# A change to a kernel

A Trainium2 kernel in raw Bass. Each change is traced through the code before it is run; then its result is given, and at the end why.

## The inputs

The reference program's inputs, by name, type and shape:

~~~text
L0_attn_x: float32 [2, 1024, 512]
L0_attn_w_qkv: float32 [512, 768]
L0_attn_w_o: float32 [512, 512]
L0_ffn_W_up: float32 [512, 512]
L0_ffn_gate_w: float32 [4, 512]
L0_ffn_expert_bias: float32 [4]
L0_ffn_lora_A: float32 [4, 8, 512]
L0_ffn_lora_B: float32 [4, 512, 8]
L1_attn_Wq: float32 [512, 512]
L1_attn_Wk: float32 [128, 512]
L1_attn_Wv: float32 [128, 512]
L1_attn_Wo: float32 [512, 512]
L1_ffn_gate_q: int32 [1792, 512]
L1_ffn_gate_absmax: float32 [14336]
L1_ffn_up_q: int32 [1792, 512]
L1_ffn_up_absmax: float32 [14336]
L1_ffn_down_q: int32 [512, 1792]
L1_ffn_down_absmax: float32 [14336]
~~~

## The kernel

This version passes the check below. Parts that the changes do not touch are left out, as marked.

~~~python
from contextlib import ExitStack
import concourse.bass as bass
from concourse import mybir
F32 = mybir.dt.float32
BF16 = mybir.dt.bfloat16
I32 = mybir.dt.int32
ALU = mybir.AluOpType
ACT = mybir.ActivationFunctionType
AX = mybir.AxisListType
P = 128
T = 2048
D = 512
KC = D // P
NT = T // P
SEQ = 1024
NB = SEQ // P
H, KV, HD = 32, 8, 16
HALF = HD // 2
QK = (H + KV) * HD
QKV = QK + KV * HD
# ... lines 21 to 26 left out
WAVES = 32
NEG = -1.0e30
TAKEN = -3.0e38
NTILE = 2 * NB
SCOL = [P * j * (j + 1) // 2 for j in range(NB + 1)]
TB = 4
TW = T // TB
DQ = M // 4
# ... lines 35 to 47 stand in the diff
    ctx = ExitStack()
    with ctx:
        sems = {}
        def sem(name):
            if name not in sems:
                sems[name] = ctx.enter_context(nc.semaphore(name))
            return sems[name]
        def sb(c, name, shape, dt=F32):
            return c.enter_context(nc.sbuf_tensor(name, shape, dt))
        resid = sb(ctx, "resid", [P, NT, D])
        identf = sb(ctx, "identf", [P, P])
        identb = sb(ctx, "identb", [P, P], BF16)
        fold = sb(ctx, "fold", [P, HD])
        causalf = sb(ctx, "causalf", [P, P])
        causalb = sb(ctx, "causalb", [P, P], BF16)
        banks = ctx.enter_context(nc.psum_tensor("banks", [P, 8, 512], F32))
        def stand_alone(eng):
            eng.wait_ge(sem("started"), 1)
        def credit_dma(eng, *names):
            for n in names:
                eng.sem_inc(sem(n), ONE_DMA)
        def credit(eng, l, *names):
            for n in names:
                eng.sem_inc(sem(f"{n}_{l}"), CREDIT)
# ... lines 72 to 77 left out
        def token_tile(i):
            return resid[:, bass.ds(i, 1), :].rearrange("p a n -> p (a n)")
        def over_tiles(eng, body):
            for seq in range(2):
                with eng.Fori(0, NB // 2 - seq) as t:
                    for k in range(2):
                        body(t * 2 + (k + seq * NB), t * 2 + k, seq, k, False)
# ... lines 85 to 92 left out
        def project_buffers(c, l):
            b = {}
            for k in range(2):
                if l == 0:
                    b["xin", k] = sb(c, f"xin{k}", [P, D])
                b["xn", k] = sb(c, f"xn{l}{k}", [P, D])
                b["xT", k] = sb(c, f"xT{l}{k}", [P, KC, P])
                b["st", k] = sb(c, f"st{l}{k}", [P, 6])
                b["mv", k] = sb(c, f"mv{l}{k}", [P, 2])
                b["sd", k] = sb(c, f"sd{l}{k}", [P, 1])
                b["rs", k] = sb(c, f"rs{l}{k}", [P, 1])
                b["r", k] = sb(c, f"r{l}{k}", [P, QK])
                b["parts", k] = sb(c, f"parts{l}{k}", [P, 3, RB, P], BF16)
                b["v", k] = sb(c, f"v{l}{k}", [P, KV * HD])
                b["zm", k] = sb(c, f"zm{l}{k}", [P, NE * NR])
                b["zT", k] = sb(c, f"zT{l}{k}", [NE * NR, P])
            for n in range(4):
                b["t", n] = sb(c, f"rope_t{l}{n}", [P, H + KV, HALF])
            b["d1"] = sb(c, f"d1{l}", [P, RB, P])
            b["wqkv"] = sb(c, f"wqkv{l}", [P, KC, QKV])
            b["cos"] = sb(c, f"cos{l}", [P, NB, HALF])
            b["sin"] = sb(c, f"sin{l}", [P, NB, HALF])
            b["eps"] = sb(c, f"eps{l}", [P, 1])
            if l == 0:
                b["wup"] = sb(c, "wup", [P, KC, D])
                b["gl"] = sb(c, "gl", [P, KC, NE + NE * NR])
                b["lb"] = sb(c, "lb", [NE * NR, D])
                b["bias"] = sb(c, "bias", [P, NE])
                b["rank"] = sb(c, "rank", [P, NE])
                for n in ("lg", "eq", "key", "oh"):
                    b[n] = sb(c, n, [P, NE])
                for n in ("mx", "mk"):
                    b[n] = sb(c, n, [P, 1])
            return b
        QKV_PS = banks[:, 0:2, :].rearrange("p a n -> p (a n)")
        UP_PS = banks[:, 2, :]
        TX_PS = banks[:, 3, :].rearrange("p (c n) -> p c n", c=KC)
        TR_PS = banks[:, 4:6, :].rearrange("p a n -> p (a n)")[:, 0:QK].rearrange("p (c n) -> p c n", c=RB)
        GL_PS = banks[:, 6, 0:NE + NE * NR]
# ... lines 132 to 136 left out
        def project_sync(eng, l, b, wqkv):
            def s(n):
                return sem(f"{n}_{l}")
# ... lines 140 to 151 left out
            for dst, src in loads:
                eng.dma_start(dst, src).then_inc(s("weights_in"), 16)
            def body(i, pos, seq, k, last):
                eng.wait_ge(sem(f"parts_ready_{l}"), CREDIT + i + 1)
                stand_alone(eng)
                for part in range(3):
                    dst = qkT[l][part, seq].rearrange("(c p) t -> p c t", p=P)
                    eng.dma_start(dst[:, :, bass.ts(pos, P)], b["parts", k][:, part]).then_inc(s(f"stored{k}"), 16)
# ... lines 160 to 164 left out
                eng.dma_start(v_d[l][seq][bass.ts(pos, P), :], b["v", k][:, :]).then_inc(s(f"stored{k}"), 16)
                if l == 1:
                    eng.dma_start(xT_d[:, :, bass.ts(i, P)], b["xT", k][:, :, :]).then_inc(s(f"stored{k}"), 16)
                elif not (isinstance(i, int)):
                    eng.wait_ge(sem("x_used_0"), CREDIT + i + 1)
                    stand_alone(eng)
                    eng.dma_start(b["xin", k][:, :], x[bass.ts(i + 2, P), :]).then_inc(s(f"x_in{k}"), 16)
            over_tiles(eng, body)
            for k in range(2):
                eng.wait_ge(sem(f"stored{k}_{l}"), ONE_DMA + slot_stores(l, NT + k, k))
        def project_tensor(pe, l, b):
            def transpose_x(i, k):
                pe.wait_ge(sem(f"xn_ready_{l}"), CREDIT + i + 1)
                for c in range(KC):
                    mm = nc.tensor.transpose(TX_PS[:, c, :], b["xn", k][:, c * P:(c + 1) * P], identf[:, :])
                mm.then_inc(sem(f"x_transposed_{l}"), 1)
# ... lines 181 to 183 left out
            def body(i, pos, seq, k, last):
                pe.wait_ge(sem(f"xT_ready_{l}"), CREDIT + i + 1)
                pe.wait_ge(sem(f"qkv_free_{l}"), CREDIT + i)
                for lo, hi in ((0, 512), (512, QKV)):
                    for c in range(KC):
                        mm = nc.tensor.matmul(QKV_PS[:, lo:hi], b["xT", k][:, c, :], b["wqkv"][:, c, lo:hi],
                                              start=(c == 0), stop=(c == KC - 1))
                mm.then_inc(sem(f"qkv_done_{l}"), 1)
                if l == 0:
# ... lines 193 to 196 left out
                    for c in range(KC):
                        mm = nc.tensor.matmul(GL_PS, b["xT", k][:, c, :], b["gl"][:, c, :],
                                              start=(c == 0), stop=(c == KC - 1))
                    mm.then_inc(sem("gl_done_0"), 1)
# ... lines 201 to 204 left out
                for c in range(RB):
                    mm = nc.tensor.transpose(TR_PS[:, c, :], b["r", k][:, c * P:(c + 1) * P], identf[:, :])
                mm.then_inc(sem(f"r_transposed_{l}"), 1)
                if l == 0:
                    pe.wait_ge(sem("zm_ready_0"), CREDIT + i + 1)
                    nc.tensor.transpose(ZT_PS, b["zm", k][:, :], identf[:, :]).then_inc(sem("z_transposed_0"), 1)
# ... lines 211 to 214 left out
        def project_scalar(act, l, b):
# ... lines 216 to 219 left out
            def copy_x(i, k):
                act.wait_ge(sem(f"x_transposed_{l}"), CREDIT + i + 1)
                nc.scalar.activation(b["xT", k][:, :, :], TX_PS, ACT.Copy).then_inc(sem(f"xT_ready_{l}"), 1)
# ... lines 223 to 226 left out
            def body(i, pos, seq, k, last):
                if not last:
                    head(i + 1, 1 - k)
                    act.wait_ge(sem(f"qkv_done_{l}" if l else "gl_done_0"), CREDIT + i)
                    if l:
                        act.wait_ge(sem(f"stored{1 - k}_1"), ONE_DMA + slot_stores(l, i + 1, 1 - k))
                    copy_x(i + 1, 1 - k)
                act.wait_ge(sem(f"r_transposed_{l}"), CREDIT + i + 1)
                act.wait_ge(sem(f"stored{k}_{l}"), ONE_DMA + slot_stores(l, i, k))
                nc.scalar.activation(b["parts", k][:, 0], TR_PS, ACT.Copy).then_inc(sem(f"part1_ready_{l}"), 1)
                if l == 0:
                    act.wait_ge(sem("z_transposed_0"), CREDIT + i + 1)
                    nc.scalar.activation(b["zT", k][:, :], ZT_PS, ACT.Copy).then_inc(sem("zT_ready_0"), 1)
            over_tiles(act, body)
        def project_vector(v, l, b):
# ... lines 242 to 257 left out
            def norm(i, k):
                if l == 0:
                    src = b["xin", k][:, :]
                    v.wait_ge(sem(f"x_in{k}_0"), (i - k) * 8 + 16)
                else:
                    src = token_tile(i)
# ... lines 264 to 317 left out
                dve.tensor_copy(b["parts", k][:, 1], b["d1"][:, :, :])
                v.drain()
                dve.tensor_tensor(b["parts", k][:, 2], b["d1"][:, :, :], b["parts", k][:, 1], ALU.subtract)
# ... lines 321 to 367 left out
        def attend_buffers(c, l):
            b = {}
            for k in range(2):
                b["K", k] = sb(c, f"K{l}{k}", [P, SEQ], BF16)
                b["Q", k] = sb(c, f"Q{l}{k}", [P, 2, SEQ], BF16)
                b["V", k] = sb(c, f"V{l}{k}", [P, NB, 32])
                b["O", k] = sb(c, f"O{l}{k}", [P, NB, 2 * HD])
                b["OT", k] = sb(c, f"OT{l}{k}", [P, 4, P])
                b["sum", k] = sb(c, f"sum{l}{k}", [P, 2, NB])
                b["rsum", k] = sb(c, f"rsum{l}{k}", [P, 2, NB])
                b["PT", k] = sb(c, f"PT{l}{k}", [P, NB, P])
                b["nmax", k] = sb(c, f"nmax{l}{k}", [P, 2, NB])
                b["P", k] = sb(c, f"P{l}{k}", [P, SEQ])
            b["zeroV"] = sb(c, f"zeroV{l}", [P, 32])
            if l == 1:
                for k in range(2):
                    b["S", k] = sb(c, f"S{k}", [P, 2, SCOL[NB]])
                    for n in STATE:
                        b[n, k] = sb(c, f"{n}{k}", [P, 2, NB])
                    b["junk", k] = sb(c, f"junk{k}", [P, SEQ], BF16)
                for n in [f"{e}{n}" for e in "pv" for n in range(1, 9)] + ["theta", "half", "minus", "cols"]:
                    b[n] = sb(c, n, [P, 2, NB])
                for k in range(3):
                    b["Y", k] = sb(c, f"Y{k}", [P, SEQ])
                b["E"] = sb(c, "E", [P, SCOL[NB]])
                b["top8"] = sb(c, "top8", [P, 2, NB, 8])
                b["pick"] = sb(c, "pick", [P, 2, NB, 8])
                b["iota8"] = sb(c, "iota8", [P, 8])
                b["after"] = sb(c, "after", [P, 2, NB, 8])
                b["settled"] = sb(c, "settled", [P, 2, NB])
                b["open"] = sb(c, "open", [P, 32])
                b["openT"] = sb(c, "openT", [P, 32])
                b["row"] = sb(c, "row", [P, 1])
                b["any"] = sb(c, "any", [1, 1], I32)
                b["quant"] = sb(c, "quant", [P, NB])
                b["kappa"] = sb(c, "kappa", [P, NB])
            return b
# ... lines 405 to 412 left out
        OT_PS = banks[:, 6, :].rearrange("p (a q) -> p a q", a=4)
        OQ_PS = banks[:, 7, 0:4 * HD].rearrange("p (a d) -> p a d", a=4)
# ... lines 415 to 417 left out
        def attend_sync(eng, l, b):
            def s(n):
                return sem(f"{n}_{l}")
            credit_dma(eng, f"o_out0_{l}", f"o_out1_{l}")
            if l == 1:
                eng.dma_start(b["quant"][:, :], quantile).then_inc(sem("tables_in"), 16)
                eng.dma_start(b["kappa"][:, :], kappa).then_inc(sem("tables_in"), 16)
            with eng.Fori(0, 2) as q:
                with eng.Fori(0, KV) as g:
                    for k in range(2):
                        w = (q * KV + g) * 2 + k
                        eng.wait_ge(sem(f"s_done_{l}"), CREDIT + (w - 1) * NTILE)
                        stand_alone(eng)
                        for part in range(3):
                            rows = qkT[l][part][bass.ds(q, 1)].rearrange("a r t -> (a r) t")
                            kr = rows[bass.ds(g * HD + H * HD, HD), :]
                            qr = rows[bass.ds(g * 4 * HD + k * 2 * HD, 2 * HD), :].rearrange("(h d) t -> d h t", d=HD)
                            for rep in range(3 if part < 2 else 2):
                                at = (3 * part + rep) * HD
                                eng.dma_start(b["Q", k][at:at + HD, :, :], qr).then_inc(s(f"qk_in{k}"), 16)
                                at = (part + 3 * rep) * HD
                                eng.dma_start(b["K", k][at:at + HD, :], kr).then_inc(s(f"qk_in{k}"), 16)
                        eng.wait_ge(sem(f"value_done_{l}"), CREDIT + (w - 1) * NTILE)
                        stand_alone(eng)
                        vr = v_d[l][bass.ds(q, 1)].rearrange("a (c p) d -> (a p) c d", p=P)
                        eng.dma_start(b["V", k][:, :, 0:HD], vr[:, :, bass.ds(g * HD, HD)]).then_inc(s(f"v_in{k}"), 16)
            for k in range(2):
                eng.wait_ge(sem(f"o_out{k}_{l}"), ONE_DMA + 16 * WAVES // 2)
        def attend_tensor(pe, l, b):
            def scores(n, k, w):
                r, j = divmod(n, NB)
                if n == 0:
                    pe.wait_ge(sem(f"qk_in{k}_{l}"), (w - k + 2) * 128)
                ps = s_ps(n)
                pe.wait_ge(sem(("p_ready_0", "s_stored_1")[l]), CREDIT + w * NTILE + (n - 1))
                for lo in range(0, width(j), 512):
                    hi = min(lo + 512, width(j))
                    nc.tensor.matmul(ps[:, lo:hi], b["Q", k][:, r, j * P:(j + 1) * P], b["K", k][:, lo:hi],
                                     start=True, stop=(hi != width(j)))
                nc.tensor.matmul(ps[:, j * P:(j + 1) * P], identb[:, :], causalb[:, :],
                                 start=False, stop=True).then_inc(sem(f"s_done_{l}"), 1)
# ... lines 459 to 466 left out
                        mm = nc.tensor.transpose(pt_ps(m)[:, c, :], b["P", n % 2][:, at:at + P], identf[:, :])
                    mm.then_inc(sem(f"turned_{l}"), 1)
            def values(n, k, w):
                j = n % NB
                if n == 0:
                    pe.wait_ge(sem(f"v_in{k}_{l}"), (w - k + 2) * 8)
                pe.wait_ge(sem(f"pt_used0_{l}"), CREDIT + w * (PT_WAVE // 2) + (PT_AT[n + 1] + 1) // 2)
                pe.wait_ge(sem(f"pt_used1_{l}"), CREDIT + w * (PT_WAVE // 2) + PT_AT[n + 1] // 2)
                if n % 4 == 0:
                    pe.wait_ge(sem(f"ot_copied_{l}"), CREDIT + w * 4 + n // 4)
                for g in range(j + 1, 4):
                    nc.tensor.matmul(OT_PS[32 * g:32 * g + 32, j % 4, :], b["zeroV"][:, :], b["PT", n % 2][:, 0, :],
                                     start=True, stop=True)
                for c in range(j + 1):
                    g = c % 4
                    mm = nc.tensor.matmul(OT_PS[32 * g:32 * g + 32, j % 4, :], b["V", k][:, c, :],
                                          b["PT", n % 2][:, c, :], start=(c < 4), stop=(c + 4 > j))
                mm.then_inc(sem(f"value_done_{l}"), 1)
            def rows(m, w):
                pe.wait_ge(sem(f"ot_copied_{l}"), CREDIT + w * 4 + (m + 1))
                pe.wait_ge(sem(f"oq_read_{l}"), CREDIT + w * 4 + m)
                for a in range(4):
                    mm = nc.tensor.matmul(OQ_PS[:, a, :], b["OT", m % 2][:, a, :], fold[:, :], start=True, stop=True)
                mm.then_inc(sem(f"rows_done_{l}"), 1)
# ... lines 491 to 523 left out
            copy(b["PT", n % 2][:, 4 * h:4 * h + blocks, :], pt_ps(m)[:, 0:blocks, :]).then_inc(
                sem(f"pt_used{m % 2}_{l}"), 1)
        def attend_scalar(act, l, b):
# ... lines 527 to 531 left out
                copy(b["OT", m % 2][:, :, :], OT_PS).then_inc(sem(f"ot_copied_{l}"), 1)
            def store(k, w):
                act.wait_ge(sem(f"o_ready_{l}"), CREDIT + w * 4 + 4)
                act.dma_start(o_d[l][bass.ds(w, 1)].rearrange("a (c p) d -> (a p) c d", p=P),
                              b["O", k][:, :, :]).then_inc(sem(f"o_out{k}_{l}"), 16)
# ... lines 537 to 541 left out
                nc.scalar.activation(b["P", n % 2][:, 0:width(j)], s_ps(n)[:, 0:width(j)], ACT.Exp,
                                     bias=b["nmax", k][:, r, j:j + 1],
                                     accum_out=b["sum", k][:, r, j:j + 1]).then_inc(sem("p_ready_0"), 1)
# ... lines 545 to 563 left out
            def one(k, w, p, r, j, func, cols, result, bias):
# ... lines 565 to 567 left out
                more = {"bias": bias} if bias is not None else {}
# ... lines 569 to 632 left out
        def bracket(eng, e, b, tmp, k, rs, signed):
            target = TOP - 3.5
            up, down, dlo, dclo, dhi, dchi, move, step = (b[f"{tmp}{n}"][:, rs, 1:NB] for n in range(1, 9))
            c = {n: b[n, k][:, rs, 1:NB] for n in STATE}
            ts, tt = e.tensor_scalar, e.tensor_tensor
# ... lines 638 to 660 left out
            both, span, counts, off, ahead = up, dlo, dclo, dhi, dchi
# ... lines 662 to 710 left out
        def attend_gpsimd(pool, b, dw):
# ... lines 712 to 721 left out
            def wave(w, k):
                for r in range(2):
                    rs = slice(r, r + 1)
# ... lines 725 to 756 left out
        def attend_vector(v, l, b):
            dve = nc.vector
            def out_rows(m, k, w):
                r, j0 = (4 * m) // NB, (4 * m) % NB
                v.wait_ge(sem(f"rows_done_{l}"), CREDIT + w * 4 + (m + 1))
                if l == 0:
                    v.wait_ge(sem("p_ready_0"), CREDIT + w * NTILE + (4 * m + 4))
                dve.reciprocal(b["rsum", k][:, r, j0:j0 + 4], b["sum", k][:, r, j0:j0 + 4])
                v.drain()
                if m == 0:
                    v.wait_ge(sem(f"o_out{k}_{l}"), ONE_DMA + (w - k) * 8)
                dve.tensor_tensor(b["O", k][:, j0:j0 + 4, r * HD:(r + 1) * HD], OQ_PS,
                                  b["rsum", k][:, r, j0:j0 + 4].rearrange("p (a o) -> p a o", o=1).to_broadcast([P, 4, HD]),
                                  ALU.mult)
# ... lines 771 to 775 left out
            if l == 0:
                credit(v, l, "max_ready", "oq_read", "o_ready", "pt_used0")
                v.drain().then_inc(sem("att_consts_0"), 1)
                def maxes(n, k, w):
                    r, j = divmod(n, NB)
                    v.wait_ge(sem("s_done_0"), CREDIT + w * NTILE + (n + 1))
# ... lines 782 to 832 left out
            def choose(k):
                c = {n: b[n, k][:, :, 1:NB] for n in STATE}
                u1, u2, u3, u4 = (b[f"v{n}"][:, :, 1:NB] for n in range(1, 5))
                pick, top, after = b["pick"], b["top8"], b["after"]
# ... lines 837 to 914 left out
            def products(k, w, left):
                for n in range(NTILE):
# ... lines 917 to 921 left out
                    dve.scalar_tensor_tensor(b["P", n % 2][:, 0:width(j)], b["S", k][:, r, x:x + width(j)],
                                             b["theta"][:, r, j:j + 1], b["E"][:, x:x + width(j)],
                                             ALU.is_ge, ALU.mult,
                                             accum_out=b["sum", k][:, r, j:j + 1]).then_inc(sem("p_ready_1"), 1)
                    if left == 2 and n > 0:
# ... lines 927 to 930 left out
                if left == 2:
                    v.wait_ge(sem("p_ready_1"), CREDIT + w * NTILE + NTILE)
                    store_scores(NTILE - 1, k, w + 2)
            def wave1(w, k, left):
# ... lines 935 to 938 left out
                products(k, w, left)
                out_rows(3, k, w)
                if left == 2:
                    end_store(k)
            for w in range(2):
                for n in range(NTILE):
# ... lines 945 to 950 stand in the diff
                b["o", k] = sb(c, f"o{l}{k}", [P, D])
                b["oT", k] = sb(c, f"oT{l}{k}", [P, KC, P])
                b["res", k] = sb(c, f"res{l}{k}", [P, D])
            b["wo"] = sb(c, f"wo{l}", [P, KC, D])
            return b
        def ot_bank(k):
            return banks[:, k, :].rearrange("p (c n) -> p c n", c=KC)
        def output_sync(eng, l, b, wo):
            if l == 1:
# ... lines 960 to 967 stand in the diff
                    eng.wait_ge(sem("y_added_1"), CREDIT + i + 1)
                    stand_alone(eng)
                    eng.dma_start(out[bass.ts(i, P), :], b["res", k][:, :]).then_inc(sem(f"out{k}"), 16)
            for k in range(2):
                load(k, 0, k)
            for seq in range(2):
                with eng.Fori(0, NB // 2 - 1) as t:
                    for k in range(2):
                        i = t * 2 + (k + seq * NB)
                        eng.wait_ge(sem(f"o_turned_{l}"), CREDIT + i + 1)
                        stand_alone(eng)
                        load(t * 2 + k + 2, seq, k)
                        store(i, k)
                for k in range(2):
                    i = (seq + 1) * NB - 2 + k
                    if seq == 0:
                        eng.wait_ge(sem(f"o_turned_{l}"), CREDIT + i + 1)
                        load(k, 1, k)
                    store(i, k)
            if l == 1:
                for k in range(2):
                    eng.wait_ge(sem(f"out{k}"), ONE_DMA + 16 * NT // 2)
        def output_tensor(pe, l, b):
            def turn(i, k):
                pe.wait_ge(sem(f"o_in{k}_{l}"), (i - k) * 8 + 16)
                pe.wait_ge(sem(f"oT_ready_{l}"), CREDIT + i - 1)
                for c in range(KC):
                    mm = nc.tensor.transpose(ot_bank(k)[:, c, :], b["o", k][:, c * P:(c + 1) * P], identf[:, :])
                mm.then_inc(sem(f"o_turned_{l}"), 1)
            credit(pe, l, "o_turned", "y_done")
            pe.wait_ge(sem(f"wo_in_{l}"), 16)
            turn(0, 0)
            def body(i, pos, seq, k, last):
                if not last:
# ... lines 1002 to 1004 left out
                for c in range(KC):
                    mm = nc.tensor.matmul(banks[:, 2 + k, :], b["oT", k][:, c, :], b["wo"][:, c, :],
                                          start=(c == 0), stop=(c == KC - 1))
                mm.then_inc(sem(f"y_done_{l}"), 1)
            over_tiles(pe, body)
        def output_scalar(act, l, b):
            credit(act, l, "oT_ready")
            def body(i, pos, seq, k, last):
                act.wait_ge(sem(f"o_turned_{l}"), CREDIT + i + 1)
                act.wait_ge(sem(f"y_done_{l}"), CREDIT + i - 1)
                nc.scalar.activation(b["oT", k][:, :, :], ot_bank(k), ACT.Copy).then_inc(sem(f"oT_ready_{l}"), 1)
            over_tiles(act, body)
        def output_vector(v, l, b):
            credit(v, l, "y_added")
            def body(i, pos, seq, k, last):
                v.wait_ge(sem(f"y_done_{l}"), CREDIT + i + 1)
                if l == 1:
                    v.wait_ge(sem(f"out{k}"), ONE_DMA + (i - k) * 8)
                dst = b["res", k][:, :] if l else token_tile(i)
# ... lines 1024 to 1050 left out
        def ffn_tensor(pe, b):
            credit(pe, "f", "gu_done", "down_done")
            with pe.Fori(0, TB // 2) as t:
                for k in range(2):
                    tb = t * 2 + k
                    pe.wait_ge(sem(f"ffx_in{k}"), t * 16 + 16)
                    for m in range(MC):
                        pe.wait_ge(sem(f"w_in{m // 2}"), 16 * 2)
                        pe.wait_ge(sem("h_ready_f"), CREDIT + tb * MC + (m - 1))
                        for u in range(2):
                            for c in range(KC):
                                mm = nc.tensor.matmul(banks[:, 2 * u + m % 2, :], b["w"][:, u, c, m * P:(m + 1) * P],
                                                      b["x", k][:, c, :], start=(c == 0), stop=(c == KC - 1))
                        mm.then_inc(sem("gu_done_f"), 1)
                    pe.wait_ge(sem("wd_in"), 16)
                    pe.wait_ge(sem("h_ready_f"), CREDIT + (tb + 1) * MC)
                    for a in range(TW // P):
                        pe.wait_ge(sem("down_added_f"), CREDIT + tb * (TW // P) + (a - 3))
                        for m in range(MC):
                            mm = nc.tensor.matmul(banks[:, 4 + a, :], b["h"][:, m, a * P:(a + 1) * P], b["wd"][:, m, :],
                                                  start=(m == 0), stop=(m == MC - 1))
                        mm.then_inc(sem("down_done_f"), 1)
        def ffn_scalar(act, b):
            credit(act, "f", "sil_ready")
            with act.Fori(0, TB) as tb:
                for m in range(MC):
                    act.wait_ge(sem("gu_done_f"), CREDIT + tb * MC + (m + 1))
                    act.wait_ge(sem("h_ready_f"), CREDIT + tb * MC + (m - 1))
                    nc.scalar.activation(b["sil", m % 2][:, :], banks[:, m % 2, :], ACT.Silu).then_inc(sem("sil_ready_f"), 1)
        def ffn_vector(v, b):
            dve = nc.vector
            credit(v, "f", "h_ready", "down_added")
            with v.Fori(0, TB) as tb:
                for m in range(MC):
                    v.wait_ge(sem("sil_ready_f"), CREDIT + tb * MC + (m + 1))
                    v.wait_ge(sem("down_done_f"), CREDIT + tb * (TW // P))
                    dve.tensor_tensor(b["h"][:, m, :], banks[:, 2 + m % 2, :], b["sil", m % 2][:, :],
                                      ALU.mult).then_inc(sem("h_ready_f"), 1)
                for a in range(TW // P):
                    i = tb * (TW // P) + a
                    v.wait_ge(sem("down_done_f"), CREDIT + i + 1)
                    dve.tensor_tensor(token_tile(i), banks[:, 4 + a, :], token_tile(i), ALU.add).then_inc(
# ... lines 1093 to 1097 left out
        dq_ctx = ExitStack()
        dq = {}
        for k in range(2):
            dq["q", k] = sb(dq_ctx, f"dq_q{k}", [P, DQ], I32)
            dq["am", k] = sb(dq_ctx, f"dq_am{k}", [P, DQ])
            dq["res", k] = sb(dq_ctx, f"dq_res{k}", [P, DQ])
        for n in ("sign", "mag", "acc"):
            dq[n] = sb(dq_ctx, f"dq_{n}", [P, DQ])
# ... lines 1106 to 1114 stand in the diff
            with ExitStack() as c:
                bufs["output", l] = output_buffers(c, l)
            if l == 0:
                dq_ctx.close()
        block = ctx.enter_context(nc.Block())
        @block.sync
        def _(sp):
            sp.sem_inc(sem("started"), 1)
# ... lines 1123 to 1129 stand in the diff
                barrier(sp, 4 * l + 3)
                output_sync(sp, l, bufs["output", l], wo)
                barrier(sp, 4 * l + 4)
        @block.tensor
        def _(pe):
# ... lines 1135 to 1141 stand in the diff
                barrier(pe, 4 * l + 3)
                output_tensor(pe, l, bufs["output", l])
                barrier(pe, 4 * l + 4)
        @block.scalar
        def _(act):
# ... lines 1147 to 1153 stand in the diff
                barrier(act, 4 * l + 3)
                output_scalar(act, l, bufs["output", l])
                barrier(act, 4 * l + 4)
        @block.vector
        def _(v):
# ... lines 1159 to 1165 stand in the diff
                barrier(v, 4 * l + 3)
                output_vector(v, l, bufs["output", l])
                barrier(v, 4 * l + 4)
        @block.gpsimd
        def _(pool):
            dequantise_gate_up(pool, dq)
# ... lines 1172 to 1177 left out
            attend_gpsimd(pool, bufs["attend", 1], dw)
# ... lines 1179 to 1184 left out
def shape_constants():
    import numpy as np
    from math import erf, exp, pi
    inv = (np.float32(1.0) / np.float32(10000.0) ** (np.arange(0, HD, 2, dtype=np.float32) / np.float32(HD))).astype(np.float32)
    angle = np.arange(SEQ, dtype=np.float32)[:, None] * inv[None, :]
    cos, sin = (np.float32(0.5) * f(angle).astype(np.float32) for f in (np.cos, np.sin))
    def normal_quantile(q):
        lo, hi = -10.0, 10.0
        for _ in range(60):
            mid = (lo + hi) / 2
            if 0.5 + 0.5 * erf(mid / 2 ** 0.5) < q:
                lo = mid
            else:
                hi = mid
        return lo
# ... lines 1200 to 1208 left out
    at = np.vander(np.arange(8) - 3.5, 8)
# ... lines 1210 to 1244 left out
~~~

## The check

Each version is built for the chip and then run in the instruction-level simulator with its race detector on. The run must end, and the outputs must be finite and agree with the reference within bounds. A version can fail by a data race, a semaphore race, a deadlock, NaN or inf, wrong values, a read of memory that it has not written, or a refusal by the build. The simulator fills memory that was never written with NaN and refuses most reads of bytes that still belong to an earlier tile.

## Change 1, to the kernel above

~~~diff
--- before.py
+++ after.py
@@ -35,13 +35,38 @@
 CREDIT = 64
 ONE_DMA = 16
 DOWN_EARLY = 5
+UNITS = 2 * KV
+STEPS = [(p, c) for p in range(NB // 2) for c in range(2 * p + 2)]
+NSTEP = len(STEPS)
+LAST_STEP = [max(s for s, (q, _) in enumerate(STEPS) if q == p) for p in range(NB // 2)]
+def max_chunks():
+    halves = [[], []]
+    for j in range(NB):
+        for lo in range(0, P * (j + 1), 512):
+            wide = min(512, P * (j + 1) - lo)
+            together = min(4, 512 // wide)
+            for h in range(0, 4, together):
+                halves[j // 4].append((j, lo, wide, tuple(range(h, h + together))))
+    return halves
+CHUNKS = max_chunks()
+NCHUNK = len(CHUNKS[0]) + len(CHUNKS[1])
+FIRST_AT, LAST_AT = 2, 17
+def chunk_steps():
+    cost = [wide * len(heads) + 128 for _, _, wide, heads in CHUNKS[0] + CHUNKS[1]]
+    at = [FIRST_AT + (LAST_AT - FIRST_AT + 1) * sum(cost[:n]) // sum(cost) for n in range(NCHUNK)]
+    return [[n for n in range(NCHUNK) if at[n] == step] for step in range(NSTEP + 1)]
+CHUNKS_AT = chunk_steps()
+PARTS_AT = [next(s for s in range(NSTEP) if len(CHUNKS[0]) - 1 in CHUNKS_AT[s]), LAST_AT]
+TURN_MAX_AT = [PARTS_AT[0] + 2, PARTS_AT[1] + 2]
+RING = 3
 POOL_JOINS = 4
 def kernel_program(nc, poly, x, wqkv0, wo0, wup, gate_lora, expert_bias, lora_b, wqkv1, wo1,
                    gate_q, gate_am, up_q, up_am, down_q, down_am,
                    rope_cos, rope_sin, ident, causal, quantile, kappa, out):
     qkT = [nc.dram_tensor(f"qkT_{l}", [3, 2, QK, SEQ], BF16, kind="Internal").ap() for l in (0, 1)]
     v_d = [nc.dram_tensor(f"v_rows_{l}", [2, SEQ, KV * HD], F32, kind="Internal").ap() for l in (0, 1)]
-    o_d = [nc.dram_tensor(f"attended_{l}", [WAVES, SEQ, 2 * HD], F32, kind="Internal").ap() for l in (0, 1)]
+    o_d = [nc.dram_tensor("attended_0", [UNITS, SEQ, 4 * HD], F32, kind="Internal").ap(),
+           nc.dram_tensor("attended_1", [WAVES, SEQ, 2 * HD], F32, kind="Internal").ap()]
     xT_d = nc.dram_tensor("xT_rows", [P, KC, T], F32, kind="Internal").ap()
     w_d = nc.dram_tensor("gate_up_weights", [2, KC, P, M], F32, kind="Internal").ap()
     wd_d = nc.dram_tensor("down_weights", [MC, P, D], F32, kind="Internal").ap()
@@ -945,6 +970,282 @@
                     store_scores(n, w, w)
                 end_store(w)
             over_waves(v, wave1)
+        def over_units(eng, unit):
+            with eng.Fori(0, UNITS // 2 - 1) as t:
+                for k in range(2):
+                    unit(t * 2 + k, k, True)
+            unit(UNITS - 2, 0, True)
+            unit(UNITS - 1, 1, False)
+        def group_buffers(c):
+            b = {}
+            for k in range(2):
+                b["K", k] = sb(c, f"gK{k}", [P, SEQ], BF16)
+                b["Q", k] = sb(c, f"gQ{k}", [P, 4, SEQ], BF16)
+                b["V", k] = sb(c, f"gV{k}", [P, NB, 32])
+                b["NM", k] = sb(c, f"gNM{k}", [P, 2, SEQ], BF16)
+                b["O", k] = sb(c, f"gO{k}", [P, NB, 4 * HD])
+                b["OT", k] = sb(c, f"gOT{k}", [P, 2 * P])
+                b["rs", k] = sb(c, f"grs{k}", [P, 2, 4])
+                b["parts", k] = sb(c, f"gparts{k}", [P, 3, 4, 4], BF16)
+                b["rest", k] = sb(c, f"grest{k}", [P, 4, 4])
+                b["turned", k] = sb(c, f"gturned{k}", [48, P], BF16)
+            for n in range(RING):
+                b["PT", n] = sb(c, f"gPT{n}", [P, 4, 2 * P])
+            b["max"] = sb(c, "gmax", [P, 4, NB])
+            b["more"] = sb(c, "gmore", [P, 4, 4])
+            b["ones"] = sb(c, "gones", [P, P], BF16)
+            return b
+        OT_BANK = banks[:, 6, 0:2 * P]
+        TURN_BANK = banks[:, 7, 0:2 * P]
+        def max_bank(n):
+            return banks[:, n % 2, :]
+        def score_banks(x):
+            return banks[:, 2 + 2 * (x % 2):4 + 2 * (x % 2), :]
+        def columns(s):
+            p, c = STEPS[s]
+            return (2 * p * P, 2 * P) if c <= 2 * p else (2 * p * P + P, P)
+        def group_sync(eng, b):
+            def load(u):
+                k, seq, g = u % 2, u // KV, u % KV
+                if u >= 2:
+                    eng.wait_ge(sem("st_done_0"), CREDIT + (u - 1) * NSTEP)
+                    eng.wait_ge(sem("max_done_0"), CREDIT + (u - 1) * NCHUNK)
+                for part in range(3):
+                    rows = qkT[0][part, seq]
+                    kr = rows[(H + g) * HD:(H + g + 1) * HD, :]
+                    qr = rows[g * 4 * HD:(g + 1) * 4 * HD, :].rearrange("(h d) t -> d h t", d=HD)
+                    for rep in range(3 if part < 2 else 2):
+                        at = (3 * part + rep) * HD
+                        eng.dma_start(b["Q", k][at:at + HD, :, :], qr).then_inc(sem(f"qk_in{k}_0"), 16)
+                        at = (part + 3 * rep) * HD
+                        eng.dma_start(b["K", k][at:at + HD, :], kr).then_inc(sem(f"qk_in{k}_0"), 16)
+            def load_v(u):
+                k, seq, g = u % 2, u // KV, u % KV
+                if u >= 2:
+                    eng.wait_ge(sem("av_done_0"), CREDIT + (u - 1) * NSTEP)
+                vr = v_d[0][seq].rearrange("(c p) d -> p c d", p=P)
+                eng.dma_start(b["V", k][:, :, 0:HD], vr[:, :, g * HD:(g + 1) * HD]).then_inc(sem(f"v_in{k}_0"), 16)
+            def spread_max(u, half):
+                k = u % 2
+                eng.wait_ge(sem("max_turned_0"), CREDIT + 2 * u + half + 1)
+                for a in range(2):
+                    for part in range(3):
+                        src = b["turned", half][part * 16 + a * 8:part * 16 + a * 8 + 8, :]
+                        dst = b["NM", k][32 * a + part:32 * a + part + 1, :, half * 512:half * 512 + 512]
+                        eng.dma_start(dst.rearrange("o h (j q) -> o h j q", q=P),
+                                      src.rearrange("(o h j) q -> o h j q", o=1, h=2)).then_inc(sem(f"nm_in{half}{k}_0"), 16)
+            def store(u):
+                k = u % 2
+                eng.wait_ge(sem("o_normal_0"), CREDIT + 4 * u + 4)
+                eng.dma_start(o_d[0][u].rearrange("(c p) d -> p c d", p=P), b["O", k][:, :, :]).then_inc(sem(f"o_out{k}_0"), 16)
+            credit_dma(eng, "o_out0_0", "o_out1_0")
+            eng.wait_ge(sem("att_consts_0"), 1)
+            for u in range(2):
+                load(u)
+                load_v(u)
+            for half in range(2):
+                spread_max(0, half)
+            for u in range(UNITS):
+                if u + 1 < UNITS:
+                    spread_max(u + 1, 0)
+                if u + 2 < UNITS:
+                    load(u + 2)
+                if u + 1 < UNITS:
+                    spread_max(u + 1, 1)
+                if u + 2 < UNITS:
+                    load_v(u + 2)
+                store(u)
+            for k in range(2):
+                eng.wait_ge(sem(f"o_out{k}_0"), ONE_DMA + 16 * UNITS // 2)
+        def group_tensor(pe, b):
+            def chunk(n, k, u):
+                j, lo, wide, heads = (CHUNKS[0] + CHUNKS[1])[n]
+                if n == 0:
+                    pe.wait_ge(sem(f"qk_in{k}_0"), (u - k + 2) * 128)
+                pe.wait_ge(sem("max_done_0"), CREDIT + u * NCHUNK + (n - 1))
+                diagonal = lo + wide == P * (j + 1)
+                for i, h in enumerate(heads):
+                    at = i * wide
+                    mm = nc.tensor.matmul(max_bank(n)[:, at:at + wide], b["Q", k][:, h, j * P:(j + 1) * P],
+                                          b["K", k][:, lo:lo + wide], start=True, stop=not diagonal)
+                    if diagonal:
+                        mm = nc.tensor.matmul(max_bank(n)[:, at + wide - P:at + wide], identb[:, :], causalb[:, :],
+                                              start=False, stop=True)
+                mm.then_inc(sem("s_done_0"), 1)
+            def turn_max(half, u, outs):
+                pe.wait_ge(sem("parts_ready_g"), CREDIT + 2 * u + half + 1)
+                pe.wait_ge(sem("o_normal_0"), CREDIT + outs)
+                pe.wait_ge(sem("max_turned_0"), CREDIT + 2 * u + half)
+                nc.tensor.matmul(banks[0:48, 7, 0:P], b["parts", half][:, :, :, :].rearrange("p a h j -> p (a h j)"),
+                                 identb[:, :], start=True, stop=True).then_inc(sem("max_in_psum_0"), 1)
+            def scores(s, k, u):
+                p, c = STEPS[s]
+                q0, wide = columns(s)
+                if s == 0:
+                    pe.wait_ge(sem(f"qk_in{k}_0"), (u - k + 2) * 128)
+                    pe.wait_ge(sem(f"nm_in0{k}_0"), (u - k + 2) * 48)
+                if p == 2 and c == 0:
+                    pe.wait_ge(sem(f"nm_in1{k}_0"), (u - k + 2) * 48)
+                pe.wait_ge(sem("p_ready_0"), CREDIT + u * NSTEP + (s - 1))
+                out = [score_banks(s)[:, a, :].rearrange("p (h q) -> p h q", h=2)[:, :, 0:wide] for a in range(2)]
+                for a in range(2):
+                    nc.tensor.matmul(out[a], b["ones"][32 * a:32 * a + 3, :], b["NM", k][32 * a:32 * a + 3, :, q0:q0 + wide],
+                                     start=True, stop=False)
+                for a in range(2):
+                    mm = nc.tensor.matmul(out[a], b["K", k][:, c * P:(c + 1) * P], b["Q", k][:, 2 * a:2 * a + 2, q0:q0 + wide],
+                                          start=False, stop=(c < 2 * p))
+                if c >= 2 * p:
+                    for a in range(2):
+                        mm = nc.tensor.matmul(out[a][:, :, 0:P], causalb[:, :],
+                                              identb[:, :].rearrange("p (o q) -> p o q", o=1).to_broadcast([P, 2, P]),
+                                              start=False, stop=True)
+                mm.then_inc(sem("st_done_0"), 1)
+            def values(s, k, u):
+                p, c = STEPS[s]
+                q0, wide = columns(s)
+                if s == 0:
+                    pe.wait_ge(sem(f"v_in{k}_0"), (u - k + 2) * 8)
+                if c == 0:
+                    pe.wait_ge(sem("ot_copied_0"), CREDIT + u * 4 + p)
+                pe.wait_ge(sem("p_ready_0"), CREDIT + u * NSTEP + (s + 1))
+                for h in range(4):
+                    mm = nc.tensor.matmul(OT_BANK[32 * h:32 * h + 32, 2 * P - wide:2 * P], b["V", k][:, c, :],
+                                          b["PT", slot(s, k)][:, h, 0:wide], start=(c == 0), stop=(c >= 2 * p))
+                mm.then_inc(sem("av_done_0"), 1)
+            def rows(p, u, turned):
+                pe.wait_ge(sem("ot_copied_0"), CREDIT + u * 4 + (p + 1))
+                pe.wait_ge(sem("o_normal_0"), CREDIT + u * 4 + p)
+                pe.wait_ge(sem("max_turned_0"), CREDIT + turned)
+                for a in range(2):
+                    mm = nc.tensor.transpose(TURN_BANK[:, a * P:(a + 1) * P], b["OT", p % 2][:, a * P:(a + 1) * P], identf[:, :])
+                mm.then_inc(sem("rows_done_0"), 1)
+            def step(s, k, u, ahead):
+                values(s, k, u)
+                if s + 2 < NSTEP:
+                    scores(s + 2, k, u)
+                elif ahead:
+                    scores(s + 2 - NSTEP, 1 - k, u + 1)
+            def unit(u, k, left):
+                for s in range(1, NSTEP + 1):
+                    if s < NSTEP:
+                        step(s, k, u, left)
+                    elif left:
+                        step(0, 1 - k, u + 1, True)
+                    if left:
+                        for n in CHUNKS_AT[s]:
+                            chunk(n, 1 - k, u + 1)
+                    done = sum(at < s for at in TURN_MAX_AT) if left else 0
+                    for p in range(NB // 2):
+                        if s == LAST_STEP[p] + 1:
+                            rows(p, u, 2 * (u + 1) + done)
+                    if left and s in TURN_MAX_AT:
+                        turn_max(TURN_MAX_AT.index(s), u + 1, 4 * u + sum(at < s for at in LAST_STEP))
+            credit(pe, 0, "s_done", "st_done", "av_done", "rows_done", "max_in_psum")
+            pe.wait_ge(sem("att_consts_0"), 1)
+            for n in range(NCHUNK):
+                chunk(n, 0, 0)
+                if n == len(CHUNKS[0]) + 2:
+                    turn_max(0, 0, 0)
+            turn_max(1, 0, 0)
+            for s in range(2):
+                scores(s, 0, 0)
+            step(0, 0, 0, True)
+            over_units(pe, unit)
+        def slot(s, k):
+            return (s + k * NSTEP) % RING
+        def group_scalar(act, b):
+            def exp(s, k, u):
+                q0, wide = columns(s)
+                act.wait_ge(sem("st_done_0"), CREDIT + u * NSTEP + (s + 1))
+                act.wait_ge(sem("av_done_0"), CREDIT + u * NSTEP + (s + 1 - RING))
+                nc.scalar.activation(b["PT", slot(s, k)][:, :, 0:wide],
+                                     score_banks(s).rearrange("p a (h q) -> p (a h) q", h=2)[:, :, 0:wide],
+                                     ACT.Exp).then_inc(sem("p_ready_0"), 1)
+            def copy_max(half, k, u):
+                act.wait_ge(sem("max_in_psum_0"), CREDIT + 2 * u + half + 1)
+                act.wait_ge(sem(f"nm_in{half}{1 - k}_0"), (u + k) * 48)
+                nc.scalar.activation(b["turned", half][:, :], banks[0:48, 7, 0:P], ACT.Copy).then_inc(sem("max_turned_0"), 1)
+            def copy_out(p, u):
+                act.wait_ge(sem("av_done_0"), CREDIT + u * NSTEP + LAST_STEP[p] + 1)
+                act.wait_ge(sem("rows_done_0"), CREDIT + u * 4 + (p - 1))
+                nc.scalar.activation(b["OT", p % 2][:, :], OT_BANK, ACT.Copy).then_inc(sem("ot_copied_0"), 1)
+            def unit(u, k, left):
+                for s in range(NSTEP):
+                    if s + 1 < NSTEP:
+                        exp(s + 1, k, u)
+                    elif left:
+                        exp(0, 1 - k, u + 1)
+                    if s in LAST_STEP:
+                        copy_out(LAST_STEP.index(s), u)
+                    if left and s in TURN_MAX_AT:
+                        copy_max(TURN_MAX_AT.index(s), 1 - k, u + 1)
+            credit(act, 0, "p_ready", "max_turned", "ot_copied")
+            act.wait_ge(sem("att_consts_0"), 1)
+            for half in range(2):
+                act.wait_ge(sem("max_in_psum_0"), CREDIT + half + 1)
+                nc.scalar.activation(b["turned", half][:, :], banks[0:48, 7, 0:P], ACT.Copy).then_inc(sem("max_turned_0"), 1)
+            exp(0, 0, 0)
+            over_units(act, unit)
+        def group_vector(v, b):
+            dve = nc.vector
+            def largest(n, u):
+                j, lo, wide, heads = (CHUNKS[0] + CHUNKS[1])[n]
+                v.wait_ge(sem("s_done_0"), CREDIT + u * NCHUNK + (n + 1))
+                first, last = heads[0], heads[-1] + 1
+                dst = b["more"][:, first:last, j - 4:j - 3] if lo else b["max"][:, first:last, j:j + 1]
+                src = max_bank(n)[:, 0:wide * len(heads)].rearrange("p (h n) -> p h n", n=wide)
+                dve.tensor_reduce(dst, src, AX.X, ALU.max).then_inc(sem("max_done_0"), 1)
+            def split(half, u):
+                top = b["max"][:, :, 4 * half:4 * half + 4]
+                parts, rest = b["parts", half], b["rest", half][:, :, :]
+                v.drain()
+                if half:
+                    dve.tensor_tensor(top, top, b["more"][:, :, :], ALU.max)
+                    v.drain()
+                v.wait_ge(sem("max_in_psum_0"), CREDIT + 2 * u + half - 1)
+                dve.tensor_scalar(parts[:, 0], top, -1.0, None, ALU.mult)
+                v.drain()
+                dve.scalar_tensor_tensor(rest, top, -1.0, parts[:, 0], ALU.mult, ALU.subtract)
+                v.drain()
+                dve.tensor_copy(parts[:, 1], rest)
+                v.drain()
+                dve.tensor_tensor(parts[:, 2], rest, parts[:, 1], ALU.subtract)
+                v.drain().then_inc(sem("parts_ready_g"), 1)
+            def normalise(p, k, u):
+                v.wait_ge(sem("rows_done_0"), CREDIT + u * 4 + (p + 1))
+                turned = TURN_BANK.rearrange("p (j h d) -> p j h d", j=2, h=4)
+                dve.reciprocal(b["rs", p % 2][:, :, :], turned[:, :, :, HD])
+                v.drain()
+                if p == 0:
+                    v.wait_ge(sem(f"o_out{k}_0"), ONE_DMA + (u - k) * 8)
+                dve.tensor_tensor(b["O", k][:, 2 * p:2 * p + 2, :].rearrange("p j (h d) -> p j h d", h=4), turned[:, :, :, 0:HD],
+                                  b["rs", p % 2][:, :, :].rearrange("p j (h o) -> p j h o", o=1).to_broadcast([P, 2, 4, HD]),
+                                  ALU.mult).then_inc(sem("o_normal_0"), 1)
+            def unit(u, k, left):
+                for s in range(1, NSTEP + 1):
+                    if left:
+                        for n in CHUNKS_AT[s]:
+                            largest(n, u + 1)
+                        if s in PARTS_AT:
+                            split(PARTS_AT.index(s), u + 1)
+                    for p in range(NB // 2):
+                        if s == LAST_STEP[p] + 1:
+                            normalise(p, k, u)
+            credit(v, 0, "max_done", "o_normal")
+            credit(v, "g", "parts_ready")
+            dve.memset(b["ones"][:, :], 1.0)
+            for k in range(2):
+                dve.memset(b["V", k][:, :, HD:32], 0.0)
+            v.drain()
+            for k in range(2):
+                dve.memset(b["V", k][:, :, HD:HD + 1], 1.0)
+            v.drain().then_inc(sem("att_consts_0"), 1)
+            for n in range(NCHUNK):
+                largest(n, 0)
+                if n == len(CHUNKS[0]) - 1:
+                    split(0, 0)
+            split(1, 0)
+            over_units(v, unit)
         def output_buffers(c, l):
             b = {}
             for k in range(2):
@@ -960,8 +1261,9 @@
                 credit_dma(eng, "out0", "out1")
             eng.dma_start(b["wo"][:, :, :], wo.rearrange("(c p) n -> p c n", p=P)).then_inc(sem(f"wo_in_{l}"), 16)
             def load(pos, seq, k):
-                src = o_d[l][seq * (WAVES // 2):(seq + 1) * (WAVES // 2), bass.ts(pos, P), :]
-                eng.dma_start(b["o", k][:, :].rearrange("p (w d) -> p w d", d=2 * HD),
+                half, wide = o_d[l].shape[0] // 2, o_d[l].shape[2]
+                src = o_d[l][seq * half:(seq + 1) * half, bass.ts(pos, P), :]
+                eng.dma_start(b["o", k][:, :].rearrange("p (w d) -> p w d", d=wide),
                               src.rearrange("w p d -> p w d")).then_inc(sem(f"o_in{k}_{l}"), 16)
             def store(i, k):
                 if l == 1:
@@ -1106,9 +1408,10 @@
         dq["token"] = sb(dq_ctx, "dq_token", [P, 1])
         bufs = {}
         for l in (0, 1):
-            for name, make in (("project", project_buffers), ("attend", attend_buffers)):
-                with ExitStack() as c:
-                    bufs[name, l] = make(c, l)
+            with ExitStack() as c:
+                bufs["project", l] = project_buffers(c, l)
+            with ExitStack() as c:
+                bufs["attend", l] = attend_buffers(c, l) if l else group_buffers(c)
             if l == 1:
                 with ExitStack() as c:
                     bufs["ffn"] = ffn_buffers(c)
@@ -1123,7 +1426,10 @@
             for l, (wqkv, wo) in enumerate(layers):
                 project_sync(sp, l, bufs["project", l], wqkv)
                 barrier(sp, 4 * l + 1)
-                attend_sync(sp, l, bufs["attend", l])
+                if l == 0:
+                    group_sync(sp, bufs["attend", 0])
+                else:
+                    attend_sync(sp, l, bufs["attend", l])
                 barrier(sp, 4 * l + 2)
                 if l == 1:
                     ffn_sync(sp, bufs["ffn"])
@@ -1135,7 +1441,10 @@
             for l in (0, 1):
                 project_tensor(pe, l, bufs["project", l])
                 barrier(pe, 4 * l + 1)
-                attend_tensor(pe, l, bufs["attend", l])
+                if l == 0:
+                    group_tensor(pe, bufs["attend", 0])
+                else:
+                    attend_tensor(pe, l, bufs["attend", l])
                 barrier(pe, 4 * l + 2)
                 if l == 1:
                     ffn_tensor(pe, bufs["ffn"])
@@ -1147,7 +1456,10 @@
             for l in (0, 1):
                 project_scalar(act, l, bufs["project", l])
                 barrier(act, 4 * l + 1)
-                attend_scalar(act, l, bufs["attend", l])
+                if l == 0:
+                    group_scalar(act, bufs["attend", 0])
+                else:
+                    attend_scalar(act, l, bufs["attend", l])
                 barrier(act, 4 * l + 2)
                 if l == 1:
                     ffn_scalar(act, bufs["ffn"])
@@ -1159,7 +1471,10 @@
             for l in (0, 1):
                 project_vector(v, l, bufs["project", l])
                 barrier(v, 4 * l + 1)
-                attend_vector(v, l, bufs["attend", l])
+                if l == 0:
+                    group_vector(v, bufs["attend", 0])
+                else:
+                    attend_vector(v, l, bufs["attend", l])
                 barrier(v, 4 * l + 2)
                 if l == 1:
                     ffn_vector(v, bufs["ffn"])
~~~

### Trace

1. Hunks in order.
 - Constants: `UNITS`=16, `STEPS`, `CHUNKS`, `RING = 3`, and the schedules `CHUNKS_AT`, `PARTS_AT`, `TURN_MAX_AT`.
 - `o_d[0]` becomes [16, 1024, 64].
 - New group functions for layer 0: SBUF K, Q, V, NM, O, OT, PT (three slots), parts and turned. Banks 0-1 hold maxima, 2-5 scores, 6 values, 7 turns. Semaphores are st_done, av_done, p_ready, max_* and nm_in*.
 - `load` in `output_sync` takes its widths from `o_d`.
 - `bufs` and the sync, tensor, scalar and vector blocks switch layer 0 to the group functions.

2. Counts. NB = 8, so `STEPS` has 2+4+6+8 = 20 entries, NSTEP = 20 and `LAST_STEP` = [1,5,11,19]. Chunks for j = 0..7 are 1,2,4,4 and 5,6,8,8, which gives 11 + 27 = 38. Could the maximum banks clash between units? `max_bank` uses `n % 2`, and 38 is even, so alternation continues across units. The wait `max_done >= CREDIT + u*NCHUNK + (n-1)` therefore covers the bank used two chunks before.

3. Input counts. Each unit issues 8 Q and 8 K transfers, 256 increments; the wait `(u - k + 2) * 128` asks 256 at u=0 and 512 at u=2. K places (part+3*rep) cover 0,3,6,1,4,7,2,5 and Q places cover 0..7, so all 128 partitions are written. `nm_in` has 6 transfers, 96, against `*48` twice. `v_in` gets 16 against `*8` twice. All match.

4. V columns 16..31: Vector sets them to 0, drains, sets column 16 to 1, and a drain raises `att_consts_0`. Sync, Tensor and Scalar wait for it, and the V loads write only columns 0..15. Nothing in V is read unwritten. NM is written only on rows 0-2 and 32-34, exactly the rows the matmul reads.

5. Prologue deadlock? Tensor issues chunks 0..13, then `turn_max(0,0,0)` waits for `parts_ready` 1. Vector's `split(0,0)` follows `largest(10)`, so it needs no later chunk. `turn_max(1,0,0)` needs `max_turned` 1, which Scalar gives after the first matmul. Sync's `spread_max(0, half)` then supplies `nm_in0` before `scores(0,0,0)`. The chain moves.

6. Source of `spread_max`: `src.rearrange("(o h j) q -> o h j q", o=1, h=2)` has a leading dimension of 1 and steps partitions in later dimensions. The Trainium skill's DMA page says such an SBUF-side pattern builds and runs on the chip but takes the partition from dimension 0 only. Whether the simulator follows that or resolves the pattern flat is not shown. It stays an open hazard for the chip, not a proved failure of this check.

7. Score banks. `scores(s)` waits for p_ready 20u+s-1, so exp s-2 has read the same bank pair; 20 is even, so parity holds between units. The `start=True` matmul opens each of the two banks separately and the K matmul accumulates. Operands are all bf16, with the three-row operands starting at partition 0 or 32. This part is sound.

8. Bank 6: `values` at c=0 waits `ot_copied >= CREDIT + 4u + p`, and c=0 always writes all 256 columns with start. `copy_out(p)` waits for rows_done 4u+p-1, the previous reader of `OT[p%2]`. Bank 7: `rows` waits o_normal and max_turned, and `turn_max` waits both as well. At s=20 `rows(3)` asks 2(u+1)+2 turned, and both turns were issued at or before s=19. The waits on both banks close.

9. PT ring: is each slot's last reader covered? `slot(s,k)` = (s + 20k) % 3, and exp waits `av_done >= CREDIT + u*NSTEP + (s + 1 - RING)`. That wait supposes the slot was last used three global steps before. First boundary, u=0 to u=1: steps 17, 18, 19 of u=0 have slots 2, 0, 1; step 0 of u=1 has 20 % 3 = 2, last used by step 17. The wait is 64+20-2, 18 values done, covering step 17. Correct here.

10. Second boundary, u=1 to u=2. With k=1, steps 17, 18, 19 use 37%3=1, 38%3=2, 39%3=0. With k=0, step 0 of u=2 uses 0%3=0. Thus `exp(19,1,1)` and the next call `exp(0,0,2)` both write `b["PT", 0]`. Forty steps are not a multiple of three, and the parity formula restarts the ring at every even unit.

11. Does another wait hold `exp(0,0,2)` back? Its av_done wait is 64 + 40 - 2, 38 value steps, which ends with step 17 of u=1. Its st_done wait is 64 + 41, met by `scores(0,0,2)`. Tensor issues those scores inside `step(18,1,1,...)`, before `step(19,...)` issues `values(19,1,1)`. So st_done says nothing of that read. Scalar's loop calls `exp(19)` at s=18 and `exp(0)` at s=19, before `copy_out(3,1)`, so the copy's av_done wait comes too late.

12. Follow the machine. After exp 18, Tensor can run values 18 and scores 0 of u=2, whose wait is p_ready 64+39. Then `values(19,1,1)` waits p_ready 64+40, given by exp 19. At that same point Scalar's exp 0 is free to write PT slot 0 with columns 0..255, while values 19 reads columns 0..127 of the same slot for four heads. No semaphore orders the read before the write. It is a write-after-read conflict between Tensor and Scalar on SBUF. Steps 1 and 2 of u=2 use slots 1 and 2, last used by 17 and 18, and their waits (39, 40) cover those.

13. Remaining places. `copy_max` for unit 1 waits 96 on the other parity's nm_in, unit 0's spread; `parts` reuse waits max_in_psum 2u+half-1, the earlier reader. `store` and the `o_out` wait agree (16 + 16 at u=2). The Q/K reload waits st_done and max_done of the old unit. `load(u+2)` needs only scores issued by step 17, so no cycle forms. `output` has 8 units of 64 columns = 512, and layer 1 keeps 16 of 32.

14. Weighing. The waits of unit 0 and its boundary come out as counted, apart from the unknown of step 6. The conflict at the entry to unit 2 is fixed by arithmetic and recurs at each odd-to-even boundary; overwritten probabilities would also spoil values, but the race detector should report the unordered accesses first. The forecast is a data race on `b["PT", 0]` between `values(19,1,1)` and `exp(0,0,2)`.

Verdict before the run: it fails with a data race (chance of passing: 4 in 100).

### Result

The version was refused by the build.

~~~text
AssertionError: Cannot rearrange SBTensorHandle or PSumTensorHandle across different partitions
  line 1423, in kernel_program: @block.sync
  line 1430, in _: group_sync(sp, bufs["attend", 0])
  line 1047, in group_sync: spread_max(0, half)
  line 1036, in spread_max: src.rearrange("(o h j) q -> o h j q", o=1, h=2)).then_inc(sem(f"nm_in{half}{k}_0"), 16)
~~~

## Why change 1 failed

Another version passed the same check. Against the failing version (the hunks that bear on the fault; one other is left out):

~~~diff
--- before.py
+++ after.py
@@ -58,7 +58,7 @@
 CHUNKS_AT = chunk_steps()
 PARTS_AT = [next(s for s in range(NSTEP) if len(CHUNKS[0]) - 1 in CHUNKS_AT[s]), LAST_AT]
 TURN_MAX_AT = [PARTS_AT[0] + 2, PARTS_AT[1] + 2]
-RING = 3
+RING = 4
 POOL_JOINS = 4
 def kernel_program(nc, poly, x, wqkv0, wo0, wup, gate_lora, expert_bias, lora_b, wqkv1, wo1,
                    gate_q, gate_am, up_q, up_am, down_q, down_am,
@@ -986,9 +986,9 @@
                 b["O", k] = sb(c, f"gO{k}", [P, NB, 4 * HD])
                 b["OT", k] = sb(c, f"gOT{k}", [P, 2 * P])
                 b["rs", k] = sb(c, f"grs{k}", [P, 2, 4])
-                b["parts", k] = sb(c, f"gparts{k}", [P, 3, 4, 4], BF16)
+                b["parts", k] = sb(c, f"gparts{k}", [P, 4, 4, 3], BF16)
                 b["rest", k] = sb(c, f"grest{k}", [P, 4, 4])
-                b["turned", k] = sb(c, f"gturned{k}", [48, P], BF16)
+                b["turned", k] = sb(c, f"gturned{k}", [12, 4 * P], BF16)
             for n in range(RING):
                 b["PT", n] = sb(c, f"gPT{n}", [P, 4, 2 * P])
             b["max"] = sb(c, "gmax", [P, 4, NB])
@@ -1028,12 +1028,10 @@
             def spread_max(u, half):
                 k = u % 2
                 eng.wait_ge(sem("max_turned_0"), CREDIT + 2 * u + half + 1)
-                for a in range(2):
-                    for part in range(3):
-                        src = b["turned", half][part * 16 + a * 8:part * 16 + a * 8 + 8, :]
-                        dst = b["NM", k][32 * a + part:32 * a + part + 1, :, half * 512:half * 512 + 512]
-                        eng.dma_start(dst.rearrange("o h (j q) -> o h j q", q=P),
-                                      src.rearrange("(o h j) q -> o h j q", o=1, h=2)).then_inc(sem(f"nm_in{half}{k}_0"), 16)
+                for h in range(4):
+                    at = 32 * (h // 2)
+                    eng.dma_start(b["NM", k][at:at + 3, h % 2, half * 512:half * 512 + 512],
+                                  b["turned", half][3 * h:3 * h + 3, :]).then_inc(sem(f"nm_in{half}{k}_0"), 16)
             def store(u):
                 k = u % 2
                 eng.wait_ge(sem("o_normal_0"), CREDIT + 4 * u + 4)
@@ -1076,16 +1074,18 @@
                 pe.wait_ge(sem("parts_ready_g"), CREDIT + 2 * u + half + 1)
                 pe.wait_ge(sem("o_normal_0"), CREDIT + outs)
                 pe.wait_ge(sem("max_turned_0"), CREDIT + 2 * u + half)
-                nc.tensor.matmul(banks[0:48, 7, 0:P], b["parts", half][:, :, :, :].rearrange("p a h j -> p (a h j)"),
-                                 identb[:, :], start=True, stop=True).then_inc(sem("max_in_psum_0"), 1)
+                for j in range(4):
+                    mm = nc.tensor.matmul(banks[0:12, 7, j * P:(j + 1) * P], b["parts", half][:, j, :, :].rearrange("p h a -> p (h a)"),
+                                          identb[:, :], start=True, stop=True)
+                mm.then_inc(sem("max_in_psum_0"), 1)
             def scores(s, k, u):
                 p, c = STEPS[s]
                 q0, wide = columns(s)
                 if s == 0:
                     pe.wait_ge(sem(f"qk_in{k}_0"), (u - k + 2) * 128)
-                    pe.wait_ge(sem(f"nm_in0{k}_0"), (u - k + 2) * 48)
+                    pe.wait_ge(sem(f"nm_in0{k}_0"), (u - k + 2) * 32)
                 if p == 2 and c == 0:
-                    pe.wait_ge(sem(f"nm_in1{k}_0"), (u - k + 2) * 48)
+                    pe.wait_ge(sem(f"nm_in1{k}_0"), (u - k + 2) * 32)
                 pe.wait_ge(sem("p_ready_0"), CREDIT + u * NSTEP + (s - 1))
                 out = [score_banks(s)[:, a, :].rearrange("p (h q) -> p h q", h=2)[:, :, 0:wide] for a in range(2)]
                 for a in range(2):
@@ -1151,20 +1151,20 @@
                 scores(s, 0, 0)
             step(0, 0, 0, True)
             over_units(pe, unit)
-        def slot(s, k):
-            return (s + k * NSTEP) % RING
+        def slot(s):
+            return s % RING
         def group_scalar(act, b):
             def exp(s, k, u):
                 q0, wide = columns(s)
                 act.wait_ge(sem("st_done_0"), CREDIT + u * NSTEP + (s + 1))
                 act.wait_ge(sem("av_done_0"), CREDIT + u * NSTEP + (s + 1 - RING))
-                nc.scalar.activation(b["PT", slot(s, k)][:, :, 0:wide],
+                nc.scalar.activation(b["PT", slot(s)][:, :, 0:wide],
                                      score_banks(s).rearrange("p a (h q) -> p (a h) q", h=2)[:, :, 0:wide],
                                      ACT.Exp).then_inc(sem("p_ready_0"), 1)
             def copy_max(half, k, u):
                 act.wait_ge(sem("max_in_psum_0"), CREDIT + 2 * u + half + 1)
-                act.wait_ge(sem(f"nm_in{half}{1 - k}_0"), (u + k) * 48)
-                nc.scalar.activation(b["turned", half][:, :], banks[0:48, 7, 0:P], ACT.Copy).then_inc(sem("max_turned_0"), 1)
+                act.wait_ge(sem(f"nm_in{half}{1 - k}_0"), (u + k) * 32)
+                nc.scalar.activation(b["turned", half][:, :], banks[0:12, 7, :], ACT.Copy).then_inc(sem("max_turned_0"), 1)
             def copy_out(p, u):
                 act.wait_ge(sem("av_done_0"), CREDIT + u * NSTEP + LAST_STEP[p] + 1)
                 act.wait_ge(sem("rows_done_0"), CREDIT + u * 4 + (p - 1))
@@ -1183,7 +1183,7 @@
             act.wait_ge(sem("att_consts_0"), 1)
             for half in range(2):
                 act.wait_ge(sem("max_in_psum_0"), CREDIT + half + 1)
-                nc.scalar.activation(b["turned", half][:, :], banks[0:48, 7, 0:P], ACT.Copy).then_inc(sem("max_turned_0"), 1)
+                nc.scalar.activation(b["turned", half][:, :], banks[0:12, 7, :], ACT.Copy).then_inc(sem("max_turned_0"), 1)
             exp(0, 0, 0)
             over_units(act, unit)
         def group_vector(v, b):
@@ -1197,19 +1197,20 @@
                 dve.tensor_reduce(dst, src, AX.X, ALU.max).then_inc(sem("max_done_0"), 1)
             def split(half, u):
                 top = b["max"][:, :, 4 * half:4 * half + 4]
-                parts, rest = b["parts", half], b["rest", half][:, :, :]
+                rest = b["rest", half][:, :, :]
+                part = [b["parts", half][:, :, :, n].rearrange("p j h -> p h j") for n in range(3)]
                 v.drain()
                 if half:
                     dve.tensor_tensor(top, top, b["more"][:, :, :], ALU.max)
                     v.drain()
                 v.wait_ge(sem("max_in_psum_0"), CREDIT + 2 * u + half - 1)
-                dve.tensor_scalar(parts[:, 0], top, -1.0, None, ALU.mult)
-                v.drain()
-                dve.scalar_tensor_tensor(rest, top, -1.0, parts[:, 0], ALU.mult, ALU.subtract)
-                v.drain()
-                dve.tensor_copy(parts[:, 1], rest)
-                v.drain()
-                dve.tensor_tensor(parts[:, 2], rest, parts[:, 1], ALU.subtract)
+                dve.tensor_scalar(part[0], top, -1.0, None, ALU.mult)
+                v.drain()
+                dve.scalar_tensor_tensor(rest, top, -1.0, part[0], ALU.mult, ALU.subtract)
+                v.drain()
+                dve.tensor_copy(part[1], rest)
+                v.drain()
+                dve.tensor_tensor(part[2], rest, part[1], ALU.subtract)
                 v.drain().then_inc(sem("parts_ready_g"), 1)
             def normalise(p, k, u):
                 v.wait_ge(sem("rows_done_0"), CREDIT + u * 4 + (p + 1))
~~~

The failing expression is the source operand in `spread_max`: `src.rearrange("(o h j) q -> o h j q", o=1, h=2)`. `src` is eight rows of `b["turned", half]`, so its first dimension is eight SBUF partitions. The pattern splits them into 1 × 2 × 4, which makes `h` and `j` steps over partitions in later dimensions. The builder asserts against this while `group_sync` is traced, at the first prologue call `spread_max(0, half)`. The destination view `"o h (j q) -> o h j q"` splits only a free dimension and is not the one named.

The rule that decides is the message's own: no rearrange of an SBUF or PSUM handle across partitions. The Trainium skill's SBUF and DMA pages state the underlying fact, that partitions come from dimension 0 alone.

The repair cures it. `parts` becomes `[P, 4, 4, 3]`, and four matmuls put block `j` at columns `j * P` of bank 7. `turned` becomes `[12, 4 * P]` with row 3h + part. Each transfer then copies `b["turned", half][3 * h:3 * h + 3, :]` with no rearrange, three rows of 512 columns into three rows of `NM`. Four transfers add 64 per half, matching two units of `* 32`.

On a chip. The build refuses this version, so no program exists and nothing reaches a chip.

The trace in hindsight. Step 6 quoted the deciding expression and saw that it steps partitions in later dimensions, then left it as "an open hazard for the chip, not a proved failure of this check". It took a chip page's "builds and runs" to cover this builder and weighed only how the simulator would resolve the view. It never asked whether `rearrange` itself accepts a split of an SBUF handle's first dimension. `turned` is `[48, P]`, eight rows are sliced, and the pattern splits that axis: this was enough to rank a refusal first, since any refusal precedes every race. Step 14 then passed over it as "the unknown of step 6".

Steps 9 to 12 recount correctly: `exp(19,1,1)` has slot 39 % 3 = 0, `exp(0,0,2)` has slot 0, and 38 finished value steps do not cover step 19. That race is likely real, but no run reached it. The passing version lacks it: `RING = 4` divides 20, `slot(s)` is `s % RING`, and the unchanged wait form covers the last user.

To carry over. When a change feeds a DMA from an SBUF tile through a rearrange, check whether the pattern splits or merges the tile's first dimension. On a raw Bass SBUF handle this builder refuses that before any race or value can matter.
